# Moving the later encoder transposes and most router transposes off the tensor engine, with an ordered sync-queue wrapper and rescheduled clears

A Trainium2 kernel in Tile, reviewed for correctness before it was run.

## The reference

~~~python
import numpy as np
import jax
import jax.numpy as jnp
def _softmax(x, axis=-1):
    return jax.nn.softmax(x, axis=axis)
def _gelu(x):
    return jax.nn.gelu(x, approximate=True)
def _silu(x):
    return jax.nn.silu(x)
def _sigmoid(x):
    return jax.nn.sigmoid(x)
def _layernorm(x, axis=-1, eps=1e-05):
    m = jnp.mean(x, axis=axis, keepdims=True)
    v = jnp.var(x, axis=axis, keepdims=True)
    return (x - m) / jnp.sqrt(v + eps)
def _scatter_add(tgt, idx, src, axis=0):
    return tgt.at[idx].add(src)
def _segment_sum(src, seg, n):
    return jax.ops.segment_sum(src, seg, n)
kernel_name = 'mk_decoder_preln_d1_seqx_r8_c8e0a4'
def setup_inputs(seed: int=0):
    np.random.seed(seed)
    _w = jnp.asarray
    def _rec_inputs():
        import jax
        import jax.numpy as jnp
        _rk = jax.random.key(seed)
        x = -7.109e-05 + 0.9999 * jax.random.normal(jax.random.fold_in(_rk, 1), (32, 128, 128), jnp.float32)
        _lenS = 128 - jax.random.randint(jax.random.fold_in(_rk, 7), (32,), 0, max(1, 128 // 4) + 1, jnp.int32)
        _lenS2 = 128 - jax.random.randint(jax.random.fold_in(_rk, 8), (32,), 0, max(1, 128 // 4) + 1, jnp.int32)
        _ctx_768P = jax.random.normal(jax.random.fold_in(_rk, 11), (32, 16, 96), jnp.float32)
        _ctx_768c = jax.random.dirichlet(jax.random.fold_in(_rk, 511), 0.3 * jnp.ones((16,), jnp.float32), (32, 128))
        _ctx_768t = jnp.einsum('bsk,bkd->bsd', _ctx_768c, _ctx_768P)
        _ctx_768t = _ctx_768t * jax.lax.rsqrt(jnp.mean(jnp.square(_ctx_768t)) + 1e-12) * 0.953939
        ctx_768 = 0.000486113 + 1.00014 * (_ctx_768t + 0.3 * jax.random.normal(jax.random.fold_in(_rk, 611), (32, 128, 96), jnp.float32))
        return (x, ctx_768)
    x, ctx_768 = _rec_inputs()
    def _L0_attn_setup():
        import jax, jax.numpy as jnp
        import numpy as np
        B, N, HID = (8, 512, 128)
        HEADS = 16
        D = HID // HEADS
        LN_EPS = 1e-05
        key = jax.random.key(seed)
        ks = jax.random.split(key, 8)
        s = 1.0 / np.sqrt(HID)
        x = jax.random.normal(ks[0], (B, N, HID), dtype=jnp.float32)
        Wh = jax.random.uniform(ks[1], (HID, HID), jnp.float32, -s, s)
        Wq = jax.random.uniform(ks[2], (HID, HID), jnp.float32, -s, s)
        Wk = jax.random.uniform(ks[3], (HID, HID), jnp.float32, -s, s)
        Wv = jax.random.uniform(ks[4], (HID, HID), jnp.float32, -s, s)
        Wo = jax.random.uniform(ks[5], (HID, HID), jnp.float32, -s, s)
        bh = jax.random.uniform(ks[6], (HID,), jnp.float32, -s, s)
        bq = jnp.zeros((HID,), jnp.float32)
        bk = jnp.zeros((HID,), jnp.float32)
        bv = jnp.zeros((HID,), jnp.float32)
        bo = jax.random.uniform(ks[7], (HID,), jnp.float32, -s, s)
        beta = jnp.full((HID,), 0.1, jnp.float32)
        ln_w = jnp.ones((HID,), jnp.float32)
        ln_b = jnp.zeros((HID,), jnp.float32)
        return {'x': x, 'Wh': Wh, 'bh': bh, 'Wq': Wq, 'bq': bq, 'Wk': Wk, 'bk': bk, 'Wv': Wv, 'bv': bv, 'beta': beta, 'ln_w': ln_w, 'ln_b': ln_b, 'Wo': Wo, 'bo': bo}
    _L0_attn_all = _L0_attn_setup()
    _L0_attn_in = {k: v for k, v in _L0_attn_all.items() if k in ('Wh', 'bh', 'Wq', 'bq', 'Wk', 'bk', 'Wv', 'bv', 'beta', 'ln_w', 'ln_b', 'Wo', 'bo')}
    del _L0_attn_all
    def _L0_xattn_setup():
        import jax, jax.numpy as jnp
        import numpy as np
        HEADS = 16
        DIM_HEAD = 64
        key = jax.random.key(seed)
        ks = jax.random.split(key, 8)
        B, S, D = (16, 512, 128)
        K, DE = (77, 96)
        inner = HEADS * DIM_HEAD
        hidden_states = jax.random.normal(ks[0], (B, S, D), dtype=jnp.float32)
        encoder_hidden_states = jax.random.normal(ks[1], (B, K, DE), dtype=jnp.float32)
        sc_q = 1.0 / np.sqrt(D)
        sc_kv = 1.0 / np.sqrt(DE)
        sc_o = 1.0 / np.sqrt(inner)
        Wq = jax.random.normal(ks[2], (D, inner), dtype=jnp.float32) * sc_q
        Wk = jax.random.normal(ks[3], (DE, inner), dtype=jnp.float32) * sc_kv
        Wv = jax.random.normal(ks[4], (DE, inner), dtype=jnp.float32) * sc_kv
        Wo = jax.random.normal(ks[5], (inner, D), dtype=jnp.float32) * sc_o
        bo = jax.random.normal(ks[6], (D,), dtype=jnp.float32) * 0.01
        return {'hidden_states': hidden_states, 'encoder_hidden_states': encoder_hidden_states, 'Wq': Wq, 'Wk': Wk, 'Wv': Wv, 'Wo': Wo, 'bo': bo}
    _L0_xattn_all = _L0_xattn_setup()
    _L0_xattn_in = {k: v for k, v in _L0_xattn_all.items() if k in ('Wq', 'Wk', 'Wv', 'Wo', 'bo')}
    del _L0_xattn_all
    def _L0_ffn_setup():
        import jax, jax.numpy as jnp
        import numpy as np
        H = 128
        I = 256
        E = 8
        B, S = (2, 128)
        def _swiglu(x, wg, wu, wd):
            return jax.nn.silu(x @ wg) * (x @ wu) @ wd
        key = jax.random.key(seed)
        ks = jax.random.split(key, 8)
        sc_h = 1.0 / np.sqrt(H)
        sc_i = 1.0 / np.sqrt(I)
        return {'hidden_states': jax.random.normal(ks[0], (B, S, H), jnp.float32), 'gate_w': jax.random.normal(ks[1], (H, E), jnp.float32) * sc_h, 'sh_gate': jax.random.normal(ks[2], (H, I), jnp.float32) * sc_h, 'sh_up': jax.random.normal(ks[3], (H, I), jnp.float32) * sc_h, 'sh_down': jax.random.normal(ks[4], (I, H), jnp.float32) * sc_i, 'rt_gate': jax.random.normal(ks[5], (E, H, I), jnp.float32) * sc_h, 'rt_up': jax.random.normal(ks[6], (E, H, I), jnp.float32) * sc_h, 'rt_down': jax.random.normal(ks[7], (E, I, H), jnp.float32) * sc_i}
    _L0_ffn_all = _L0_ffn_setup()
    _L0_ffn_in = {k: v for k, v in _L0_ffn_all.items() if k in ('gate_w', 'sh_gate', 'sh_up', 'sh_down', 'rt_gate', 'rt_up', 'rt_down')}
    del _L0_ffn_all
    return {'x': x, 'ctx_768': ctx_768, 'L0_attn_Wh': _L0_attn_in['Wh'], 'L0_attn_bh': _L0_attn_in['bh'], 'L0_attn_Wq': _L0_attn_in['Wq'], 'L0_attn_bq': _L0_attn_in['bq'], 'L0_attn_Wk': _L0_attn_in['Wk'], 'L0_attn_bk': _L0_attn_in['bk'], 'L0_attn_Wv': _L0_attn_in['Wv'], 'L0_attn_bv': _L0_attn_in['bv'], 'L0_attn_beta': _L0_attn_in['beta'], 'L0_attn_ln_w': _L0_attn_in['ln_w'], 'L0_attn_ln_b': _L0_attn_in['ln_b'], 'L0_attn_Wo': _L0_attn_in['Wo'], 'L0_attn_bo': _L0_attn_in['bo'], 'L0_xattn_Wq': _L0_xattn_in['Wq'], 'L0_xattn_Wk': _L0_xattn_in['Wk'], 'L0_xattn_Wv': _L0_xattn_in['Wv'], 'L0_xattn_Wo': _L0_xattn_in['Wo'], 'L0_xattn_bo': _L0_xattn_in['bo'], 'L0_ffn_gate_w': _L0_ffn_in['gate_w'], 'L0_ffn_sh_gate': _L0_ffn_in['sh_gate'], 'L0_ffn_sh_up': _L0_ffn_in['sh_up'], 'L0_ffn_sh_down': _L0_ffn_in['sh_down'], 'L0_ffn_rt_gate': _L0_ffn_in['rt_gate'], 'L0_ffn_rt_up': _L0_ffn_in['rt_up'], 'L0_ffn_rt_down': _L0_ffn_in['rt_down']}
def reference(x, ctx_768, L0_attn_Wh, L0_attn_bh, L0_attn_Wq, L0_attn_bq, L0_attn_Wk, L0_attn_bk, L0_attn_Wv, L0_attn_bv, L0_attn_beta, L0_attn_ln_w, L0_attn_ln_b, L0_attn_Wo, L0_attn_bo, L0_xattn_Wq, L0_xattn_Wk, L0_xattn_Wv, L0_xattn_Wo, L0_xattn_bo, L0_ffn_gate_w, L0_ffn_sh_gate, L0_ffn_sh_up, L0_ffn_sh_down, L0_ffn_rt_gate, L0_ffn_rt_up, L0_ffn_rt_down):
    import jax
    import jax.numpy as jnp
    def _L0_attn_ref(x, Wh, bh, Wq, bq, Wk, bk, Wv, bv, beta, ln_w, ln_b, Wo, bo):
        import jax, jax.numpy as jnp
        import numpy as np
        B, N, HID = (8, 512, 128)
        HEADS = 16
        D = HID // HEADS
        LN_EPS = 1e-05
        b, n, _ = x.shape
        h = x @ Wh + bh
        q = jax.nn.sigmoid(x @ Wq + bq).reshape(b, n, D, HEADS)
        k = jax.nn.sigmoid(x @ Wk + bk).reshape(b, n, D, HEADS)
        v = (x @ Wv + bv).reshape(b, n, D, HEADS)
        kv = jnp.einsum('bndh,bnmh->bdmh', k, v)
        num = jnp.einsum('bndh,bdmh->bnmh', q, kv)
        k_sum = jnp.einsum('bndh->bdh', k)
        den = jnp.einsum('bndh,bdh->bnh', q, k_sum)[:, :, None, :]
        attn = (num / den).reshape(b, n, HEADS * D)
        mu = jnp.mean(attn, axis=-1, keepdims=True)
        var = jnp.var(attn, axis=-1, keepdims=True)
        ln = (attn - mu) * jax.lax.rsqrt(var + LN_EPS) * ln_w + ln_b
        gated = ln * (h + beta)
        out = jax.nn.relu(gated @ Wo + bo)
        return out
    def _L0_xattn_ref(hidden_states, encoder_hidden_states, Wq, Wk, Wv, Wo, bo):
        import jax, jax.numpy as jnp
        import numpy as np
        HEADS = 16
        DIM_HEAD = 64
        B, S, D = hidden_states.shape
        K = encoder_hidden_states.shape[1]
        H, Dh = (HEADS, DIM_HEAD)
        scale = 1.0 / np.sqrt(Dh)
        q = hidden_states @ Wq
        k = encoder_hidden_states @ Wk
        v = encoder_hidden_states @ Wv
        q = q.reshape(B, S, H, Dh).transpose(0, 2, 1, 3)
        k = k.reshape(B, K, H, Dh).transpose(0, 2, 1, 3)
        v = v.reshape(B, K, H, Dh).transpose(0, 2, 1, 3)
        scores = jnp.einsum('bhsd,bhkd->bhsk', q, k) * scale
        probs = jax.nn.softmax(scores, axis=-1)
        out = jnp.einsum('bhsk,bhkd->bhsd', probs, v)
        out = out.transpose(0, 2, 1, 3).reshape(B, S, H * Dh)
        out = out @ Wo + bo
        return out
    def _L0_ffn_ref(hidden_states, gate_w, sh_gate, sh_up, sh_down, rt_gate, rt_up, rt_down):
        import jax, jax.numpy as jnp
        import numpy as np
        H = 128
        I = 256
        E = 8
        B, S = (2, 128)
        def _swiglu(x, wg, wu, wd):
            return jax.nn.silu(x @ wg) * (x @ wu) @ wd
        b, s, h = hidden_states.shape
        x = hidden_states.reshape(-1, h)
        logits = x @ gate_w
        top_val = jnp.max(logits, axis=-1, keepdims=True)
        top_id = jnp.argmax(logits, axis=-1)
        score = jax.nn.sigmoid(top_val)
        xs = x * score
        g = jnp.einsum('th,ehi->eti', xs, rt_gate)
        u = jnp.einsum('th,ehi->eti', xs, rt_up)
        act = jax.nn.silu(g) * u
        y = jnp.einsum('eti,eih->eth', act, rt_down)
        onehot = jax.nn.one_hot(top_id, E, dtype=x.dtype)
        routed = jnp.einsum('eth,te->th', y, onehot)
        shared = _swiglu(x, sh_gate, sh_up, sh_down)
        return (shared + routed).reshape(b, s, h)
    x = x + _L0_attn_ref(_layernorm(x, axis=-1), L0_attn_Wh, L0_attn_bh, L0_attn_Wq, L0_attn_bq, L0_attn_Wk, L0_attn_bk, L0_attn_Wv, L0_attn_bv, L0_attn_beta, L0_attn_ln_w, L0_attn_ln_b, L0_attn_Wo, L0_attn_bo)
    x = x + _L0_xattn_ref(_layernorm(x, axis=-1), ctx_768, L0_xattn_Wq, L0_xattn_Wk, L0_xattn_Wv, L0_xattn_Wo, L0_xattn_bo)
    x = x + _L0_ffn_ref(_layernorm(x, axis=-1), L0_ffn_gate_w, L0_ffn_sh_gate, L0_ffn_sh_up, L0_ffn_sh_down, L0_ffn_rt_gate, L0_ffn_rt_up, L0_ffn_rt_down)
    return x
_drawn_inputs = setup_inputs
def setup_inputs(seed=0):
    import zlib
    import numpy as np
    out = dict(_drawn_inputs(seed))
    spreads = {'L0_attn_bq': (0.0, 2.0),
     'L0_attn_bk': (0.0, 2.0),
     'L0_attn_bv': (0.0, 0.1),
     'L0_attn_beta': (0.10000000149011612, 0.6),
     'L0_attn_ln_w': (1.0, 0.2),
     'L0_attn_ln_b': (0.0, 0.1)}
    factors = {'L0_attn_Wq': 4.618}
    for name, (base, spread) in spreads.items():
        noise = np.random.default_rng([zlib.crc32(name.encode()), seed]).standard_normal(out[name].shape)
        drawn = base * np.exp(spread * noise) if base else spread * noise
        out[name] = jnp.asarray(drawn.astype(out[name].dtype))
    for name, factor in factors.items():
        out[name] = (out[name] * factor).astype(out[name].dtype)
    return out
~~~

## The kernel before

This version passed the check below.

Parts that the change does not touch are left out, as marked.

~~~python
from contextlib import ExitStack
import concourse.bass as bass
import concourse.tile as tile
from concourse import mybir
from concourse.masks import make_identity, make_upper_triangular
from concourse._compat import with_exitstack
from concourse.bass_primitives import RegisterHandles
from concourse.expressions import RuntimeValue
F32 = mybir.dt.float32
I32 = mybir.dt.int32
U32 = mybir.dt.uint32
AF = mybir.ActivationFunctionType
ALU = mybir.AluOpType
AX = mybir.AxisListType
P = 128
EPS = 1e-5
class InTurn:
    def __init__(self, tc, engine):
        self.tc, self.engine, self.on = tc, engine, False
        self.last, self.transfers = None, []
    def __getattr__(self, name):
        def issue(*operands, **more):
            transfer = name.endswith("dma_start")
            behind = [] if self.last is None else [self.last]
            if not transfer:
                behind += self.transfers
            with ExitStack() as turn:
                if self.on:
                    for one in behind:
                        turn.enter_context(self.tc.issue_after(one.ins))
                made = getattr(self.engine, name)(*operands, **more)
            if transfer:
                self.transfers.append(made)
            else:
                self.last, self.transfers = made, []
            return made
        return issue
@with_exitstack
def kernel_body(
    ctx: ExitStack,
    tc: tile.TileContext,
    x: bass.AP,
    enc: bass.AP,
    a_wh: bass.AP,
    a_bh: bass.AP,
# ... lines 46 to 69 left out
):
    nc = tc.nc
    B, S, D = x.shape
    DE = enc.shape[2]
    INNER = c_wq.shape[1]
    NE, _, FF = rt_gate.shape
    HA = 16
    DA = D // HA
    HX = 16
    DH = INNER // HX
    NJ = INNER // P
    GT = 4
    NG = B // GT
    GW = GT * S
    NC = FF // P
    CAP = B * S
    NT = B * S // P + NE - 1
    XROW = D + 4
    QSCALE = 1.0 / float(DH) ** 0.5
    const = ctx.enter_context(tc.tile_pool(name="const", bufs=1))
    small = ctx.enter_context(tc.tile_pool(name="small", bufs=4))
    dram = ctx.enter_context(
        tc.tile_pool(name="dram", bufs=1, space=bass.MemoryType.DRAM)
    )
    ps_mm = ctx.enter_context(
        tc.tile_pool(name="ps_mm", bufs=4, space=bass.MemoryType.PSUM)
    )
    pairs_part = ctx.enter_context(ExitStack())
    ps_pair = pairs_part.enter_context(
        tc.tile_pool(name="ps_pair", bufs=1, space=bass.MemoryType.PSUM)
# ... lines 100 to 102 left out
    def pair(side, name):
        return ps_pair.tile([P, 2, 512], F32, tag=f"pair{side}", name=name)
    def bank(name):
        pool = singles[handed["n"] // 4 % len(singles)]
        handed["n"] += 1
        return pool.tile([P, 512], F32, tag="mm", name=name)
    xg = []
    def load_x(g, *queues):
        t = const.tile([P, GT, D], F32, tag=f"x{g}", name=f"x{g}")
# ... lines 112 to 121 left out
    ident = const.tile([P, P], F32, tag="ident", name="ident")
    make_identity(nc, ident)
    nhalf = const.tile([P, GT], F32, tag="nhalf", name="nhalf")
    nc.gpsimd.memset(nhalf, -0.5)
    inv_e = const.tile([P, GT], F32, tag="inv_e", name="inv_e")
    nc.gpsimd.memset(inv_e, 0.36787944117144233)
    onesP = const.tile([P, P], F32, tag="onesP", name="onesP")
    nc.gpsimd.memset(onesP, 1.0)
    behind = const.tile([P, P], F32, tag="behind", name="behind")
    make_upper_triangular(nc, behind, 1.0, diag=False)
    nc.gpsimd.tensor_tensor(behind, behind, onesP, ALU.subtract)
    zero8 = const.tile([P, NE], F32, tag="zero8", name="zero8")
    nc.gpsimd.memset(zero8, 0.0)
    same = {}
    for k in (GT // 2, GT):
        same[k] = const.tile([P, NE * k], F32, tag=f"same{k}", name=f"same{k}")
        nc.gpsimd.memset(same[k], 1.0)
        nc.gpsimd.memset(same[k].rearrange("p (e t) -> p e t", t=k)[:, :, 0], 0.0)
    region = const.tile([P, NE], F32, tag="region", name="region")
    for e in range(NE):
        nc.gpsimd.memset(region[:, e : e + 1], float(e * CAP))
    roundup = const.tile([P, NE], F32, tag="roundup", name="roundup")
    for e in range(NE):
        nc.gpsimd.memset(roundup[:, e : e + 1], float(e * CAP - (P - 1)))
    tileno = const.tile([P, NT], F32, tag="tileno", name="tileno")
# ... lines 147 to 153 left out
    tilerow = const.tile([P, NT], F32, tag="tilerow", name="tilerow")
# ... lines 155 to 161 left out
    rank = const.tile([P, NE], F32, tag="rank", name="rank")
    for e in range(NE):
        nc.gpsimd.memset(rank[:, e : e + 1], float(NE - e))
    hsel = const.tile([P, HA], F32, tag="hsel", name="hsel")
    hmask = const.tile([P, D + HA], F32, tag="hmask", name="hmask")
    second_part = ctx.enter_context(ExitStack())
    pb = second_part.enter_context(tc.tile_pool(name="pb", bufs=3))
    pe = second_part.enter_context(tc.tile_pool(name="pe", bufs=2))
    pq = second_part.enter_context(tc.tile_pool(name="pq", bufs=8))
    first_part = ctx.enter_context(ExitStack())
    wa = first_part.enter_context(tc.tile_pool(name="wa", bufs=1))
    wq_a = wa.tile([P, D], F32, tag="wq_a", name="wq_a")
    wkv_a = wa.tile([P, 2 * D], F32, tag="wkv_a", name="wkv_a")
    bkv_r = wa.tile([P, 2 * D], F32, tag="bkv_r", name="bkv_r")
# ... lines 176 to 179 left out
    nc.scalar.dma_start(out=wq_a, in_=a_wq)
    def column(src, name, queue):
        t = wa.tile([P, 1], F32, tag=name, name=name)
        queue.dma_start(out=t, in_=src.rearrange("(p o) -> p o", o=1))
        return t
    bq_c = column(a_bq, "bq_c", nc.scalar)
    eg_of = {}
    def load_e(g):
        if g < NG:
            t = pe.tile([P, GT, DE], F32, tag="eg", name=f"eg{g}")
            nc.sync.dma_start(
                out=t, in_=enc[g * GT : (g + 1) * GT].rearrange("b s d -> s b d")
            )
            eg_of[g] = t
    load_e(0)
    wk_x = const.tile([DE, INNER], F32, tag="wk_x", name="wk_x")
    load_x(1, nc.sync)
    for k in range(2):
        half = slice(k * INNER // 2, (k + 1) * INNER // 2)
        nc.sync.dma_start(out=wk_x[:, half], in_=c_wk[:, half])
    wh_a = wa.tile([P, D], F32, tag="wh_a", name="wh_a")
    nc.sync.dma_start(out=wh_a, in_=a_wh)
    bh_c = column(a_bh, "bh_c", nc.sync)
    beta_c = column(a_beta, "beta_c", nc.sync)
    lnw_c = column(a_lnw, "lnw_c", nc.sync)
    lnb_c = column(a_lnb, "lnb_c", nc.sync)
    wo_a = wa.tile([P, D], F32, tag="wo_a", name="wo_a")
    nc.sync.dma_start(out=wo_a, in_=a_wo)
    bo_a = wa.tile([P, D], F32, tag="bo_a", name="bo_a")
    nc.sync.dma_start(out=bo_a, in_=a_bo.partition_broadcast(P))
    hb_c = wa.tile([P, 1], F32, tag="hb_c", name="hb_c")
    def late_constants():
# ... lines 212 to 218 left out
    wq_x = const.tile([P, INNER], F32, tag="wq_x", name="wq_x")
    nc.sync.dma_start(out=wq_x, in_=c_wq)
    wv_x = const.tile([DE, INNER], F32, tag="wv_x", name="wv_x")
    nc.sync.dma_start(out=wv_x, in_=c_wv)
    wo_x = const.tile([P, NJ, D], F32, tag="wo_x", name="wo_x")
    nc.sync.dma_start(out=wo_x, in_=c_wo.rearrange("(j p) d -> p j d", p=P))
    bo_x = const.tile([P, D], F32, tag="bo_x", name="bo_x")
    nc.sync.dma_start(out=bo_x, in_=c_bo.partition_broadcast(P))
    load_e(1)
    for g in range(2, NG):
        load_x(g, nc.sync)
    gw_f = const.tile([P, NE], F32, tag="gw_f", name="gw_f")
    nc.sync.dma_start(out=gw_f, in_=gate_w)
    wg_f = const.tile([P, FF], F32, tag="wg_f", name="wg_f")
    wu_f = const.tile([P, FF], F32, tag="wu_f", name="wu_f")
    wd_f = const.tile([P, NC, D], F32, tag="wd_f", name="wd_f")
    NROW = NE * CAP + 8 * P
    xsort = dram.tile([NROW, XROW], F32, tag="xsort", name="xsort")
    ytok = dram.tile([B * S + 8 * P, D], F32, tag="ytok", name="ytok")
    pa = first_part.enter_context(tc.tile_pool(name="pa", bufs=2))
    def load_ffn():
        nc.sync.dma_start(out=wg_f, in_=sh_gate)
        nc.sync.dma_start(out=wu_f, in_=sh_up)
        nc.sync.dma_start(out=wd_f, in_=sh_down.rearrange("(c p) h -> p c h", p=P))
    zeros = const.tile([P, 4, XROW], F32, tag="zeros", name="zeros")
    nc.gpsimd.memset(zeros, 0.0)
    nc.gpsimd.memset(zeros[:, :, D], 1.0e6)
    nobody = const.tile([P, 8], F32, tag="nobody", name="nobody")
# ... lines 247 to 253 left out
    tokno = const.tile([P, NG, GT], F32, tag="tokno", name="tokno")
    nc.gpsimd.iota(
        tokno,
        [[GT * S, NG], [S, GT]],
        base=0,
        channel_multiplier=1,
# ... lines 260 to 262 left out
    def clear_sorted(g):
        n = GT * S
        first = [e * CAP + g * n for e in range(NE)]
        if g == NG - 1:
            first += range(NE * CAP, NROW, n)
        for r in first:
            ins = nc.sync.dma_start(
                out=xsort[r : r + n].rearrange("(p k) d -> p k d", p=P), in_=zeros
            )
            for put in sorted_by:
                tc.declare_no_dep(ins.ins, put.ins, reason="those rows lie in front")
            cleared_by.append(ins)
    def unordered(ins, done, why):
        for other in done:
            tc.declare_no_dep(ins.ins, other.ins, reason=why)
        done.append(ins)
    sorted_by, stored_by = [], []
    pe_, dve, act_, pool_ = (
        InTurn(tc, e) for e in (nc.tensor, nc.vector, nc.scalar, nc.gpsimd)
    )
    def moments(name):
        stats = small.tile([P, GT, 6], F32, tag="stats", name=f"st_{name}")
        mv = small.tile([P, GT, 2], F32, tag="mv", name=f"mv_{name}")
        return stats, mv
    def moment(src, of, t):
        dve.bn_stats(of[0][:, t, :], src[:, t, :])
        dve.bn_aggr(of[1][:, t, :], of[0][:, t, :])
    def deviation(of, name, part=slice(0, GT)):
        var = small.tile([P, GT], F32, tag="var", name=f"var_{name}")
        dve.tensor_scalar(var[:, part], of[1][:, part, 1], EPS, None, ALU.add)
        rstd = small.tile([P, GT], F32, tag="rstd", name=f"rstd_{name}")
        pool_.tensor_tensor(rstd[:, part], var[:, part], nhalf[:, part], ALU.pow)
        return of[1], rstd
    def statistics(src, name, part=slice(0, GT)):
        of = moments(name)
        for t in range(part.start, part.stop):
            moment(src, of, t)
        return deviation(of, name, part)
    def normalized(src, of, pool, name, part=slice(0, GT)):
        mv, rstd = of
        xn = pool.tile([P, GT, D], F32, tag="xn", name=f"xn_{name}")
        for t in range(part.start, part.stop):
            dve.tensor_scalar(
                xn[:, t, :],
                src[:, t, :],
                mv[:, t, 0:1],
                rstd[:, t : t + 1],
                ALU.subtract,
                ALU.mult,
            )
        return xn
    def transposed(src, n, rows, name, ps=None, first=0):
        ps = bank(name) if ps is None else ps
        for t in range(first, first + n):
            pe_.transpose(ps[0:rows, t * P : (t + 1) * P], src[:, t, :], ident)
        return ps
    side = {"now": None}
    def spot(fixed):
        return fixed if side["now"] is None else side["now"]
    W = D + HA
    def attention(g, fixed=None):
        def ours(name):
            return pair(spot(fixed), name)
        xr = xg[g]
        yield "S1"
        of = statistics(xr, f"a{g}")
        yield "M1"
        xn = normalized(xr, of, pa, f"a{g}")
        yield "P1"
        ps = transposed(xn, GT, P, "", ours(f"xnTp_a{g}")[:, 0])
        yield "E2"
        xnT = pa.tile([P, GW], F32, tag="xnT", name=f"xnT_a{g}")
        act_.copy(xnT, ps)
        kv = pa.tile([P, GT, 2 * D + HA], F32, tag="kv", name=f"kv_a{g}")
        pool_.memset(kv[:, :, 2 * D : 2 * D + HA], 1.0)
        yield "P2"
        kvps = []
        kv2 = ours(f"kvp{g}")
        for a in range(2):
            kvp = kv2[:, a].rearrange("p (t c) -> p t c", t=2)
            for t in range(2):
                rows = slice((2 * a + t) * S, (2 * a + t + 1) * S)
                pe_.matmul(
                    kvp[:, t, :], lhsT=xnT[:, rows], rhs=wkv_a, start=True, stop=True
                )
            kvps.append(kvp)
        qp = bank(f"qp{g}")
        pe_.matmul(qp, lhsT=wq_a, rhs=xnT, start=True, stop=True)
        yield "E3"
        for a in range(2):
            dve.tensor_tensor(
# ... lines 354 to 358 left out
        ks = pa.tile([P, GT, D], F32, tag="ks", name=f"ks_a{g}")
        qT = pa.tile([P, GW], F32, tag="qT", name=f"qT_a{g}")
        if g == 0:
            act_.activation(ks, kv[:, :, 0:D], AF.Sigmoid)
        act_.activation(qT, qp, AF.Sigmoid, bias=bq_c)
        if g != 0:
            act_.activation(ks, kv[:, :, 0:D], AF.Sigmoid)
        yield "P1"
        stps = []
        st2 = ours(f"stp{g}")
        for a in range(2):
            stp = st2[:, a, 0 : 2 * W].rearrange("p (t c) -> p t c", t=2)
            for t in range(2):
                pe_.matmul(
                    stp[:, t, :],
                    lhsT=ks[:, 2 * a + t, :],
# ... lines 375 to 380 left out
        st = pa.tile([P, GT, W], F32, tag="st", name=f"st_a{g}")
        for a in range(2):
# ... lines 383 to 387 left out
            )
        yield "P2"
        nds = []
        nd4 = ours(f"ndp{g}")
        for a in range(2):
            nd2 = nd4[:, a, 0 : 2 * W].rearrange("p (b w) -> p b w", b=2)
            for b in range(2):
                t = 2 * a + b
                pe_.matmul(
                    nd2[:, b, :],
                    lhsT=qT[:, t * S : (t + 1) * S],
# ... lines 399 to 402 left out
            nds.append(nd2)
        yield "E3"
        rden = small.tile([P, 2, 2, HA], F32, tag="rden", name=f"rden{g}")
        att = pa.tile([P, GT, D], F32, tag="att", name=f"att{g}")
        for a in range(2):
            dve.reciprocal(rden[:, a], nds[a][:, :, D:W])
            dve.tensor_tensor(
                att[:, 2 * a : 2 * a + 2, :].rearrange("p b (m h) -> p b m h", h=HA),
                nds[a][:, :, 0:D].rearrange("p b (m h) -> p b m h", h=HA),
                rden[:, a].unsqueeze(2).to_broadcast([P, 2, DA, HA]),
                ALU.mult,
            )
        yield "S1"
        of = statistics(att, f"n{g}")
        yield "M1"
        an = normalized(att, of, pa, f"n{g}")
        yield "P1"
        hl = ours(f"hlp{g}")
        hp = hl[:, 0]
        pe_.matmul(hp, lhsT=wh_a, rhs=xnT, start=True, stop=True)
        lnp = transposed(an, GT, P, "", hl[:, 1])
        yield "E2"
        lnT = pa.tile([P, GW], F32, tag="lnT", name=f"lnT{g}")
        act_.activation(lnT, lnp, AF.Identity, bias=lnb_c, scale=lnw_c)
        gT = pa.tile([P, GW], F32, tag="gT", name=f"gT{g}")
        dve.scalar_tensor_tensor(gT, hp, hb_c, lnT, ALU.add, ALU.mult)
        yield "P2"
        oe = ours(f"oep{g}")
        op = oe[:, 0]
        op4 = op.rearrange("p (t c) -> p t c", t=GT)
        for t in range(GT):
            pe_.matmul(
                op4[:, t, :],
                lhsT=gT[:, t * S : (t + 1) * S],
# ... lines 437 to 439 left out
            )
        if g not in eT_of:
            ep = transposed(eg_of[g], GT, DE, "", oe[:, 1])
        yield "E3"
        turned = None
        if g not in eT_of:
            eT_of[g] = pe.tile([DE, GW], F32, tag="eT", name=f"eT{g}")
            turned = act_.copy(eT_of[g], ep[0:DE, :])
            load_e(g + 2)
        ob = pa.tile([P, GT, D], F32, tag="ob", name=f"ob{g}")
        made = dve.tensor_tensor(
            ob, op4, bo_a.unsqueeze(1).to_broadcast([P, GT, D]), ALU.add
        )
        if turned is not None:
            tc.declare_no_dep(made.ins, turned.ins, reason="both read, other banks")
        dve.scalar_tensor_tensor(xr, ob, 0.0, xr, ALU.max, ALU.add)
    x3T = {}
    counted = {"n": region}
    steps = [(g, s, b) for g in range(NG) for s in range(2) for b in range(GT)]
    eT_of, xnT_of, qk_of, asked = {}, {}, {}, set()
    def encoder(g, evict):
        eT = pe.tile([DE, GW], F32, tag="eT", name=f"eT{g}")
        eT_of[g] = eT
        evict(eT, transposed(eg_of[g], GT, DE, f"eTp{g}")[0:DE, :])
        load_e(g + 2)
    def prologue(g, fixed=None):
        xr = xg[g]
        yield "S1"
        of = moments(f"b{g}")
        for t in range(GT):
            if g == 1 and t == GT // 2:
                yield "S3"
            moment(xr, of, t)
        of = deviation(of, f"b{g}")
        yield "M1"
        xn = normalized(xr, of, pe, f"b{g}")
        yield "P1"
        ps = pair(spot(fixed), f"xnTp_b{g}")
        xp = transposed(xn, GT, P, "", ps[:, 0])
        yield "E2"
        xnT_of[g] = pe.tile([P, GW], F32, tag="xnT", name=f"xnT_b{g}")
        act_.copy(xnT_of[g], xp)
        pool_.tensor_tensor(
            xr, xr, bo_x.unsqueeze(1).to_broadcast([P, GT, D]), ALU.add
        )
    def keys(g, s, j, evict):
        cols = slice((4 * s + j) * P, (4 * s + j + 1) * P)
        t = pq.tile([P, 2, GW], F32, tag="qk", name=f"qk{g}_{s}_{j}")
        kp = bank(f"xkp{g}_{s}_{j}")
        pe_.matmul(kp, lhsT=wk_x[:, cols], rhs=eT_of[g], start=True, stop=True)
        evict(t[:, 1, :], kp)
        qk_of[g, s, j] = t
    def queries(g, s, j):
        cols = slice((4 * s + j) * P, (4 * s + j + 1) * P)
        asked.add((g, s, j))
        qp = bank(f"xqp{g}_{s}_{j}")
        pe_.matmul(qp, lhsT=wq_x[:, cols], rhs=xnT_of[g], start=True, stop=True)
        act_.activation(qk_of[g, s, j][:, 0, :], qp, AF.Copy, scale=QSCALE)
    v_of, sc_of, pr_of, sums_of, prT_of, oT_of = {}, {}, {}, {}, {}, {}
    def values(k):
        g, s, b = steps[k]
        vp = bank(f"vp{k}")
        pe_.matmul(
            vp,
            lhsT=eT_of[g][:, b * S : (b + 1) * S],
            rhs=wv_x[:, s * 512 : (s + 1) * 512],
            start=True,
            stop=True,
        )
        v_of[k] = pb.tile([P, 512], F32, tag="v", name=f"v{k}")
        dve.tensor_copy(v_of[k], vp)
    def scores(k):
        g, s, b = steps[k]
        rows = slice(b * S, (b + 1) * S)
        sc = pair(k % 2, f"sc{k}")
        for j in range(4):
            for p in range(2):
                half = slice(p * DH, (p + 1) * DH)
                pe_.matmul(
                    sc[:, p, j * P : (j + 1) * P],
                    lhsT=qk_of[g, s, j][half, 0, rows],
                    rhs=qk_of[g, s, j][half, 1, rows],
                    start=True,
                    stop=True,
                )
        sc_of[k] = sc
    def largest(k):
        sc = sc_of[k]
        nmax = small.tile([P, 8], F32, tag="nmax", name=f"nmax{k}")
# ... lines 529 to 535 left out
        pr_of[k] = pb.tile([P, 2, 4, P], F32, tag="pr", name=f"pr{k}")
        sums_of[k] = small.tile([P, 8], F32, tag="sums", name=f"sums{k}")
        sc_of[k] = sc, nmax
    def exponentials(k):
        sc, nmax = sc_of.pop(k)
        for p in range(2):
            for j in range(4):
                act_.activation(
                    pr_of[k][:, p, j, :],
                    sc[:, p, j * P : (j + 1) * P],
# ... lines 546 to 549 left out
    def divide(k):
        pr = pr_of[k].rearrange("p a j k -> p (a j) k")
        rs = small.tile([P, 8], F32, tag="rs", name=f"rs{k}")
        dve.reciprocal(rs, sums_of.pop(k))
        pool_.tensor_tensor(
            pr, pr, rs.unsqueeze(2).to_broadcast([P, 8, P]), ALU.mult
        )
    def turn(k):
        pr = pr_of.pop(k)
        prT = pb.tile([P, 2, 512], F32, tag="prT", name=f"prT{k}")
        dve.tensor_copy(prT[:, 0, :], transposed(pr[:, 0], 4, P, f"prTa{k}"))
        act_.copy(prT[:, 1, :], transposed(pr[:, 1], 4, P, f"prTb{k}"))
        prT_of[k] = prT
    def mix(k):
        av = bank(f"avp{k}")
        v, prT = v_of.pop(k), prT_of.pop(k)
        for j in range(4):
            for p in range(2):
                h = 2 * j + p
                pe_.matmul(
                    av[p * DH : (p + 1) * DH, j * P : (j + 1) * P],
                    lhsT=v[:, h * DH : (h + 1) * DH],
# ... lines 572 to 575 left out
        oT_of[k] = pb.tile([P, 4, S], F32, tag="oT", name=f"oT{k}")
        dve.tensor_copy(oT_of[k].rearrange("p j s -> p (j s)"), av)
    def project(k):
        g, s, b = steps[k]
        oT, xr = oT_of.pop(k), xg[g]
        yp = bank(f"xyp{k}")
        for j in range(4):
            pe_.matmul(
                yp[:, 0:D],
                lhsT=oT[:, j, :],
                rhs=wo_x[:, 4 * s + j, :],
                start=(j == 0),
# ... lines 588 to 590 left out
    def router(g, part=slice(0, GT)):
        t0, n = part.start, part.stop - part.start
        name = f"{g}" if n == GT else f"{g}_{t0}"
        yield "S2"
        of = statistics(xg[g], f"c{name}", part)
        yield "M1"
        x3 = normalized(xg[g], of, pe, f"c{name}", part)
        yield "P1"
        ps = transposed(x3, n, P, f"x3Tp{name}", first=t0)
        yield "E2"
        if t0 == 0:
            x3T[g] = const.tile([P, GW], F32, tag=f"x3T{g}", name=f"x3T{g}")
        xt = x3T[g]
        act_.copy(xt[:, t0 * S : (t0 + n) * S], ps[:, t0 * S : (t0 + n) * S])
        yield "P2"
        lp = bank(f"lp{name}")
        for t in range(n):
            pe_.matmul(
                lp[:, t * NE : (t + 1) * NE],
                lhsT=xt[:, (t0 + t) * S : (t0 + t + 1) * S],
                rhs=gw_f,
                start=True,
                stop=True,
            )
        yield "E3"
        lg = lp[:, 0 : n * NE].rearrange("p (t e) -> p t e", e=NE)
        if n == GT:
            lg = small.tile([P, n, NE], F32, tag="lg", name=f"lg{name}")
            dve.tensor_copy(lg.rearrange("p t e -> p (t e)"), lp[:, 0 : n * NE])
        yield "S1"
        top = small.tile([P, n], F32, tag=f"top_{n}", name=f"top{name}")
        dve.tensor_reduce(top, lg, AX.X, ALU.max)
        eq = small.tile([P, n, NE], F32, tag=f"eq_{n}", name=f"eq{name}")
# ... lines 624 to 626 left out
        rk = small.tile([P, n, NE], F32, tag=f"rk_{n}", name=f"rk{name}")
        dve.tensor_tensor(
            rk, eq, rank.unsqueeze(1).to_broadcast([P, n, NE]), ALU.mult
        )
        first = small.tile([P, n], F32, tag=f"first_{n}", name=f"first{name}")
        dve.tensor_reduce(first, rk, AX.X, ALU.max)
        oh = small.tile([P, NE, n], F32, tag=f"oh_{n}", name=f"oh{name}")
        dve.tensor_tensor(
            oh.rearrange("p e t -> p t e"),
            rk,
            first.unsqueeze(2).to_broadcast([P, n, NE]),
            ALU.is_equal,
        )
        en = small.tile([P, n], F32, tag=f"en_{n}", name=f"en{name}")
        pool_.tensor_tensor(en, inv_e[:, 0:n], top, ALU.pow)
        xs = pe.tile([P, GT, XROW], F32, tag="xs", name=f"xs{name}")
        row = small.tile([P, n], U32, tag=f"row_{n}", name=f"row{name}")
        def scored():
            en1 = small.tile([P, n], F32, tag=f"en1_{n}", name=f"en1{name}")
            dve.tensor_scalar(en1, en, 1.0, None, ALU.add)
            score = small.tile([P, n], F32, tag=f"score_{n}", name=f"score{name}")
            dve.reciprocal(score, en1)
            pool_.memset(xs[:, part, D:XROW], 0.0)
            dve.tensor_copy(xs[:, part, D], tokno[:, g, part])
            dve.tensor_tensor(
                xs[:, part, 0:D],
                x3[:, part],
                score.unsqueeze(2).to_broadcast([P, n, D]),
                ALU.mult,
            )
        def count():
            ohf = oh.rearrange("p e t -> p (e t)")
            cp = bank(f"cp{name}")
            pe_.matmul(cp[:, 0 : n * NE], lhsT=behind, rhs=ohf, start=True, stop=True)
            pe_.matmul(
                cp[:, n * NE : 2 * n * NE], lhsT=onesP, rhs=ohf, start=True, stop=True
            )
            return cp
        def placed(cp):
            upto = small.tile([P, NE, n], F32, tag=f"upto_{n}", name=f"upto{name}")
            dve.tensor_tensor_scan(
# ... lines 668 to 670 left out
                0.0,
                ALU.mult,
                ALU.add,
            )
            earlier = counted["n"]
            counted["n"] = small.tile([P, NE], F32, tag="count", name=f"count{name}")
            dve.tensor_tensor(counted["n"], upto[:, :, n - 1], earlier, ALU.add)
            pos = small.tile([P, NE, n], F32, tag=f"pos_{n}", name=f"pos{name}")
# ... lines 679 to 688 left out
            rowno = small.tile([P, n], F32, tag=f"rowno_{n}", name=f"rowno{name}")
# ... lines 690 to 711 left out
    table = const.tile([P, NT + 1], I32, tag="table", name="table")
    experts = const.tile([P, NT + 1], I32, tag="experts", name="experts")
    def plan():
        n = small.tile([P, NE], I32, tag="n", name="n_all")
        dve.tensor_tensor(n, counted["n"], roundup, ALU.subtract)
        need = small.tile([P, NE], I32, tag="need", name="need")
# ... lines 718 to 720 left out
        cum = small.tile([P, NE], F32, tag="cum", name="cum")
        dve.tensor_tensor_scan(cum, need, zero8, 0.0, ALU.add, ALU.add)
        left = small.tile([P, NE], F32, tag="left", name="left")
        dve.tensor_scalar(left, need, -float(P), float(CAP), ALU.mult, ALU.add)
        yield
        past = const.tile([P, NT, NE - 1], F32, tag="past", name="past")
# ... lines 727 to 732 left out
        away = const.tile([P, NT, NE - 1], F32, tag="away", name="away")
# ... lines 734 to 739 left out
        gone = small.tile([P, NT], F32, tag="gone", name="gone")
# ... lines 741 to 744 left out
        which = small.tile([P, NT], F32, tag="which", name="which")
# ... lines 746 to 750 left out
    def hidden(g, c):
# ... lines 752 to 760 left out
        if c == 0:
            act_of[g] = pools["g"].tile(
                [P, NC, GW], F32, tag="act", name=f"act{g}", bufs=3
            )
        sl = pools["g"].tile([P, GW], F32, tag="sl", name=f"sl{g}_{c}")
# ... lines 766 to 810 left out
    def finish():
        if begun:
            for _ in begun.pop(0)[1]:
                pass
    def numbers(ap, engine):
        loads, got = nc.values_load_multi_w_load_instructions(
            ap,
# ... lines 818 to 823 left out
    SURE = NT - 4
# ... lines 825 to 832 left out
    def fetch(i, n):
# ... lines 834 to 837 left out
        for k, at in enumerate(firsts[0:n]):
            xt = pools["w"].tile([P, XROW], F32, tag="xt", name=f"xt{i + k}", bufs=NT)
            get = nc.sync.dma_start(out=xt, in_=xsort[bass.ds(at, P), :])
            for put in cleared_by + sorted_by:
                tc.add_manual_dep(
# ... lines 843 to 850 left out
    ENGINES = {
# ... lines 852 to 855 left out
    places = {name: [] for name in ENGINES}
    def learn(n, names=("pe", "dve", "act")):
        for name in names:
            engine, kind = ENGINES[name]
# ... lines 860 to 866 left out
    def routed(i, xt):
        wt = pools["w"].tile([P, 2 * FF], F32, tag="wt", name=f"wt{i}")
# ... lines 869 to 875 left out
        xT = pools["c"].tile([P, P], F32, tag="xT", name=f"xT{i}")
# ... lines 877 to 888 left out
        sl = pools["c"].tile([P, NC, P], F32, tag="rsl", name=f"rsl{i}")
        act_.activation(sl, gu[:, 0:NC, :], AF.Silu)
        act = pools["c"].tile([P, NC, P], F32, tag="ract", name=f"ract{i}", bufs=5)
# ... lines 892 to 896 left out
        for c in range(NC):
            pe_.matmul(
                yp[:, 0:D],
                lhsT=act[:, c, :],
                rhs=pools["down"].rearrange("p e c d -> p (e c d)")[
                    :, c * D : c * D + (NE - 1) * FF + D
                ][:, bass.ds(places["pe"][i], D)],
                start=(c == 0),
                stop=(c == NC - 1),
            )
        yt = pools["c"].tile([P, D], F32, tag="yt", name=f"yt{i}", bufs=8)
        dve.tensor_copy(yt, yp[:, 0:D])
        at = rows[:, i : i + 1]
        dve.tensor_tensor(
            at, xt[:, D : D + 1], nobody[:, i % 8 : i % 8 + 1], ALU.min
        )
        put = pool_.indirect_dma_start(
            out=ytok,
            out_offset=bass.IndirectOffsetOnAxis(ap=at, axis=0),
            in_=yt,
            in_offset=None,
        )
        unordered(put, stored_by, "every token is in one tile")
    def gather(g, queue):
        yg = pools["w"].tile([P, GT, D], F32, tag="yg", name=f"yg{g}", bufs=NG)
        get = queue.dma_start(
            out=yg,
            in_=ytok[g * GW : (g + 1) * GW].rearrange("(b s) d -> s b d", s=S),
        )
        for put in stored_by:
            tc.add_manual_dep(
                get.ins,
                put.ins.name,
                mybir.DependencyInfo(
                    mybir.DependencyClass.Sync, mybir.DependencyReason.DATA
                ),
                reason="the group's tokens",
            )
        return yg
    def store(g, queue, of=slice(0, GT)):
        queue.dma_start(
# ... lines 938 to 941 left out
    def whole_experts(pool, name, of):
        pools[name] = pool.tile([P, NE * FF], F32, tag=name, name=name, bufs=1)
        nc.sync.dma_start(
            out=pools[name].rearrange("p (e i) -> p e i", e=NE),
            in_=of.rearrange("e h i -> h e i"),
        )
    beside = []
    HEAD = NG - 4
    def begin(work, then=None):
        beside.append([next(work), work, then])
    def place(*which):
        for at in which:
            for one in list(beside):
                if one[0] == at:
                    one[0] = next(one[1], None)
                    if one[0] is None:
                        beside.remove(one)
                        if one[2] is not None:
                            begin(one[2]())
    for engine in (pe_, dve, act_, pool_):
        engine.on = True
    def whole(g):
        yield from attention(g, g)
        yield from prologue(g, g)
    def key(k):
        keys(0, k // 4, k % 4, act_.copy)
    def busy(n):
        spare = bank("spare")
        for _ in range(n):
            pe_.matmul(spare[:, 0:P], lhsT=ident, rhs=ident, start=True, stop=True)
    one, two = whole(0), whole(1)
    next(one), next(two)
    busy(8)
    next(one)
    late_constants()
    encoder(0, act_.copy)
    busy(4)
    next(one)
# ... lines 980 to 1015 left out
    for j in range(4):
        queries(0, 0, j)
    next(two)
    beside.append(["M1", two, None])
    n = len(steps)
    for a in range(0, n, 2):
        both = (a, a + 1)
        scores(a)
        scores(a + 1)
        largest(a)
        place("S1")
        if a:
            mix(a - 2)
            mix(a - 1)
        place("S3")
        largest(a + 1)
        exponentials(a)
        for k in both:
            if k + GT < n and steps[k + GT] not in asked:
                queries(*steps[k + GT])
        place("M1")
        divide(a)
        if a:
            project(a - 2)
            project(a - 1)
            if a % 8 == 2 and 2 < a < n - 8 or a == n - 8:
                begin(router(steps[a - 1 if a == n - 8 else a - 3][0]))
        for k in both:
            if k not in v_of:
                values(k)
        side["now"] = 0
        place("P1")
        if a >= n - 4:
            within["pair"] = 0
            products()
        exponentials(a + 1)
        place("E1")
        divide(a + 1)
        place("E2")
        if a == n - 2:
            next(begun[0][1])
        if a == 0:
            for k in (GT + 2, GT + 3):
                queries(*steps[k])
        for k in both:
            if k + GT + 2 < n and steps[k + GT + 2] not in qk_of:
                keys(*steps[k + GT + 2], act_.copy)
            if k == a:
                turn(a)
        if a == 0:
            values(2)
        if a == n - 2:
            early = router(NG - 1, slice(0, GT // 2))
            next(early)
            next(early)
        place("S2", "M2")
        side["now"] = 1
        place("P2")
        if a >= n - 6:
            within["pair"] = 1
            products()
        place("E3")
        if a == n - 2:
            next(begun[1][1])
            finish()
        while begun and a < n - 2:
            finish()
        turn(a + 1)
        if a == 0:
            place("S1")
        if a % 8 == 2:
            clear_sorted(a // 8)
            g = a // 8 + 2
            if g < NG:
                begin(attention(g), lambda g=g: prologue(g))
        if a == 12:
            load_ffn()
        if a == n - 8:
            first_part.close()
            pools["g"] = ctx.enter_context(tc.tile_pool(name="pg", bufs=2, side="right"))
            pools["c"] = ctx.enter_context(tc.tile_pool(name="pc", bufs=4, side="right"))
            pd = ctx.enter_context(tc.tile_pool(name="pd", bufs=1, side="right"))
            pools["down"] = pd.tile([P, NE, NC, D], F32, tag="wdr", name="wdr")
            for c in range(NC):
                nc.sync.dma_start(
                    out=pools["down"][:, :, c],
                    in_=rt_down[:, c * P : (c + 1) * P, :].rearrange("e p d -> p e d"),
                )
            whole_experts(pd, "up", rt_up)
            pieces += [
                (g, down(g) if c is None else hidden(g, c))
                for g, c in (
                    (0, 0), (0, 1), (1, 0), (1, 1), (2, 0), (2, 1), (0, None),
# ... lines 1109 to 1111 left out
    EXPERTS = 20
    pairs_part.close()
    singles.append(
        ctx.enter_context(
            tc.tile_pool(name="ps_more", bufs=4, space=bass.MemoryType.PSUM)
# ... lines 1117 to 1119 left out
    within["pair"] = None
    late = router(NG - 1, slice(GT // 2, GT))
    next(early)
    mix(n - 2)
# ... lines 1124 to 1131 left out
    project(n - 1)
    place("M2")
    assert not beside
    next(late)
    next(late)
# ... lines 1137 to 1173 left out
    pools["w"] = ctx.enter_context(tc.tile_pool(name="pw", bufs=4, reuse_waits="tile"))
    whole_experts(pools["w"], "gate", rt_gate)
    rows = const.tile([P, NT], U32, tag="rows", name="rows")
    TOGETHER = 13
# ... lines 1178 to 1180 left out
    AHEAD = 3
# ... lines 1182 to 1186 left out
    learn(EXPERTS, ("pe",))
    def tiles(first, end):
        going = []
        for i in range(first, end + 7):
# ... lines 1191 to 1220 left out
    got = {g: gather(g, nc.sync) for g in range(NG)}
    def added(g, engine):
        engine.tensor_tensor(xg[g], xg[g], got[g], ALU.add)
    def stored(g, engine):
        added(g, engine)
        store(g, nc.sync)
# ... lines 1227 to 1254 left out
_INS = [
# ... lines 1256 to 1263 left out
_OUTS = [((32, 128, 128), "float32")]
def kernel(**inputs):
# ... lines 1266 to 1272 left out
    for name in _INS:
        a = _np.ascontiguousarray(inputs[name])
        arrays[f"in_{name}_dram"] = a
        args.append(nc.dram_tensor(f"in_{name}_dram", a.shape, _mybir.dt.from_np(a.dtype), kind="ExternalInput").ap())
    for i, (shape, dtype) in enumerate(_OUTS):
        dt = _mybir.dt.from_np(_np.dtype(dtype))
        args.append(nc.dram_tensor(f"out_{i}_dram", shape, dt, kind="ExternalOutput").ap())
# ... lines 1280 to 1285 left out
~~~

## The change

The kernel takes transpose work off TensorE and PSUM eviction work off ScalarE in the pipelined middle part. Encoder groups 2 and up are loaded already transposed, one batch per DMA. For router groups 0 to 5, the normalized activations are turned by VectorE 32x32 block transposes, and a DRAM round trip then rearranges the blocks. A strict `InTurn` wrapper keeps these sync-queue transfers in program order, and the clears, the first query evictions and the second iteration's stages are moved to balance the engines.

~~~diff
--- before.py
+++ after.py
@@ -14,14 +14,14 @@
 AX = mybir.AxisListType
 P = 128
 EPS = 1e-5
 class InTurn:
-    def __init__(self, tc, engine):
-        self.tc, self.engine, self.on = tc, engine, False
+    def __init__(self, tc, engine, strict=False):
+        self.tc, self.engine, self.on, self.strict = tc, engine, False, strict
         self.last, self.transfers = None, []
     def __getattr__(self, name):
         def issue(*operands, **more):
-            transfer = name.endswith("dma_start")
+            transfer = name.endswith("dma_start") and not self.strict
             behind = [] if self.last is None else [self.last]
             if not transfer:
                 behind += self.transfers
             with ExitStack() as turn:
@@ -182,11 +182,19 @@
         t = wa.tile([P, 1], F32, tag=name, name=name)
         queue.dma_start(out=t, in_=src.rearrange("(p o) -> p o", o=1))
         return t
     bq_c = column(a_bq, "bq_c", nc.scalar)
-    eg_of = {}
-    def load_e(g):
-        if g < NG:
+    eg_of, eT_of = {}, {}
+    def load_e(g, b=0):
+        if 2 <= g < NG:
+            if b == 0:
+                t = pe.tile([DE, GT, S], F32, tag="eT", name=f"eT{g}", bufs=3)
+                eT_of[g] = t.rearrange("p b s -> p (b s)")
+            sp_.dma_start(
+                out=eT_of[g][:, b * S : (b + 1) * S],
+                in_=enc[g * GT + b].rearrange("s d -> d s"),
+            )
+        elif g < 2:
             t = pe.tile([P, GT, DE], F32, tag="eg", name=f"eg{g}")
             nc.sync.dma_start(
                 out=t, in_=enc[g * GT : (g + 1) * GT].rearrange("b s d -> s b d")
             )
@@ -265,9 +273,9 @@
         first = [e * CAP + g * n for e in range(NE)]
         if g == NG - 1:
             first += range(NE * CAP, NROW, n)
         for r in first:
-            ins = nc.sync.dma_start(
+            ins = sp_.dma_start(
                 out=xsort[r : r + n].rearrange("(p k) d -> p k d", p=P), in_=zeros
             )
             for put in sorted_by:
                 tc.declare_no_dep(ins.ins, put.ins, reason="those rows lie in front")
@@ -279,8 +287,9 @@
     sorted_by, stored_by = [], []
     pe_, dve, act_, pool_ = (
         InTurn(tc, e) for e in (nc.tensor, nc.vector, nc.scalar, nc.gpsimd)
     )
+    sp_ = InTurn(tc, nc.sync, strict=True)
     def moments(name):
         stats = small.tile([P, GT, 6], F32, tag="stats", name=f"st_{name}")
         mv = small.tile([P, GT, 2], F32, tag="mv", name=f"mv_{name}")
         return stats, mv
@@ -315,8 +324,22 @@
         ps = bank(name) if ps is None else ps
         for t in range(first, first + n):
             pe_.transpose(ps[0:rows, t * P : (t + 1) * P], src[:, t, :], ident)
         return ps
+    def begin_turning(src, name):
+        blocks = pb.tile([P, GT * D], F32, tag="oT", name=f"blocks_{name}")
+        dve.transpose(out=blocks, in_=src.rearrange("p t d -> p (t d)"))
+        there = dram.tile([P, GT * D], F32, tag="there", name=f"there_{name}", bufs=2)
+        sp_.dma_start(out=there, in_=blocks)
+        return there
+    def end_turning(there, out):
+        for j in range(D // 32):
+            sp_.dma_start(
+                out=out[32 * j : 32 * (j + 1), :].rearrange(
+                    "r (t i s) -> r t i s", t=GT, s=32
+                ),
+                in_=there.rearrange("(i r) (t j s) -> j r t i s", r=32, t=GT, s=32)[j],
+            )
     side = {"now": None}
     def spot(fixed):
         return fixed if side["now"] is None else side["now"]
     W = D + HA
@@ -442,11 +465,11 @@
             ep = transposed(eg_of[g], GT, DE, "", oe[:, 1])
         yield "E3"
         turned = None
         if g not in eT_of:
-            eT_of[g] = pe.tile([DE, GW], F32, tag="eT", name=f"eT{g}")
+            eT = pe.tile([DE, GT, S], F32, tag="eT", name=f"eT{g}", bufs=3)
+            eT_of[g] = eT.rearrange("p b s -> p (b s)")
             turned = act_.copy(eT_of[g], ep[0:DE, :])
-            load_e(g + 2)
         ob = pa.tile([P, GT, D], F32, tag="ob", name=f"ob{g}")
         made = dve.tensor_tensor(
             ob, op4, bo_a.unsqueeze(1).to_broadcast([P, GT, D]), ALU.add
         )
@@ -455,14 +478,13 @@
         dve.scalar_tensor_tensor(xr, ob, 0.0, xr, ALU.max, ALU.add)
     x3T = {}
     counted = {"n": region}
     steps = [(g, s, b) for g in range(NG) for s in range(2) for b in range(GT)]
-    eT_of, xnT_of, qk_of, asked = {}, {}, {}, set()
+    xnT_of, qk_of, asked = {}, {}, set()
     def encoder(g, evict):
-        eT = pe.tile([DE, GW], F32, tag="eT", name=f"eT{g}")
-        eT_of[g] = eT
+        eT = pe.tile([DE, GT, S], F32, tag="eT", name=f"eT{g}", bufs=3)
+        eT_of[g] = eT = eT.rearrange("p b s -> p (b s)")
         evict(eT, transposed(eg_of[g], GT, DE, f"eTp{g}")[0:DE, :])
-        load_e(g + 2)
     def prologue(g, fixed=None):
         xr = xg[g]
         yield "S1"
         of = moments(f"b{g}")
@@ -488,14 +510,17 @@
         kp = bank(f"xkp{g}_{s}_{j}")
         pe_.matmul(kp, lhsT=wk_x[:, cols], rhs=eT_of[g], start=True, stop=True)
         evict(t[:, 1, :], kp)
         qk_of[g, s, j] = t
-    def queries(g, s, j):
+    def queries(g, s, j, by=None):
         cols = slice((4 * s + j) * P, (4 * s + j + 1) * P)
         asked.add((g, s, j))
         qp = bank(f"xqp{g}_{s}_{j}")
         pe_.matmul(qp, lhsT=wq_x[:, cols], rhs=xnT_of[g], start=True, stop=True)
-        act_.activation(qk_of[g, s, j][:, 0, :], qp, AF.Copy, scale=QSCALE)
+        if by is None:
+            act_.activation(qk_of[g, s, j][:, 0, :], qp, AF.Copy, scale=QSCALE)
+        else:
+            by.tensor_scalar(qk_of[g, s, j][:, 0, :], qp, QSCALE, None, ALU.mult)
     v_of, sc_of, pr_of, sums_of, prT_of, oT_of = {}, {}, {}, {}, {}, {}
     def values(k):
         g, s, b = steps[k]
         vp = bank(f"vp{k}")
@@ -594,16 +619,24 @@
         yield "S2"
         of = statistics(xg[g], f"c{name}", part)
         yield "M1"
         x3 = normalized(xg[g], of, pe, f"c{name}", part)
-        yield "P1"
-        ps = transposed(x3, n, P, f"x3Tp{name}", first=t0)
-        yield "E2"
         if t0 == 0:
             x3T[g] = const.tile([P, GW], F32, tag=f"x3T{g}", name=f"x3T{g}")
         xt = x3T[g]
-        act_.copy(xt[:, t0 * S : (t0 + n) * S], ps[:, t0 * S : (t0 + n) * S])
-        yield "P2"
+        aside = g < NG - 2
+        if aside:
+            there = begin_turning(x3, f"c{name}")
+            yield "E2"
+            end_turning(there, xt)
+            yield "S2"
+            yield "P1"
+        else:
+            yield "P1"
+            ps = transposed(x3, n, P, f"x3Tp{name}", first=t0)
+            yield "E2"
+            act_.copy(xt[:, t0 * S : (t0 + n) * S], ps[:, t0 * S : (t0 + n) * S])
+            yield "P2"
         lp = bank(f"lp{name}")
         for t in range(n):
             pe_.matmul(
                 lp[:, t * NE : (t + 1) * NE],
@@ -611,9 +644,9 @@
                 rhs=gw_f,
                 start=True,
                 stop=True,
             )
-        yield "E3"
+        yield "E2" if aside else "E3"
         lg = lp[:, 0 : n * NE].rearrange("p (t e) -> p t e", e=NE)
         if n == GT:
             lg = small.tile([P, n, NE], F32, tag="lg", name=f"lg{name}")
             dve.tensor_copy(lg.rearrange("p t e -> p (t e)"), lp[:, 0 : n * NE])
@@ -957,9 +990,9 @@
                     if one[0] is None:
                         beside.remove(one)
                         if one[2] is not None:
                             begin(one[2]())
-    for engine in (pe_, dve, act_, pool_):
+    for engine in (pe_, dve, act_, pool_, sp_):
         engine.on = True
     def whole(g):
         yield from attention(g, g)
         yield from prologue(g, g)
@@ -1031,10 +1064,12 @@
         largest(a + 1)
         exponentials(a)
         for k in both:
             if k + GT < n and steps[k + GT] not in asked:
-                queries(*steps[k + GT])
-        place("M1")
+                queries(*steps[k + GT], by=dve if a == 0 else None)
+        apart = a == 2
+        if not apart:
+            place("M1")
         divide(a)
         if a:
             project(a - 2)
             project(a - 1)
@@ -1043,16 +1078,20 @@
         for k in both:
             if k not in v_of:
                 values(k)
         side["now"] = 0
-        place("P1")
+        if apart:
+            place("M1")
+        else:
+            place("P1")
         if a >= n - 4:
             within["pair"] = 0
             products()
         exponentials(a + 1)
         place("E1")
         divide(a + 1)
-        place("E2")
+        if not apart:
+            place("E2")
         if a == n - 2:
             next(begun[0][1])
         if a == 0:
             for k in (GT + 2, GT + 3):
@@ -1067,8 +1106,10 @@
         if a == n - 2:
             early = router(NG - 1, slice(0, GT // 2))
             next(early)
             next(early)
+        if apart:
+            place("P1", "E2")
         place("S2", "M2")
         side["now"] = 1
         place("P2")
         if a >= n - 6:
@@ -1082,10 +1123,15 @@
             finish()
         turn(a + 1)
         if a == 0:
             place("S1")
+        if a > 0:
+            load_e((a - 2) // 8 + 2, (a - 2) % 8 // 2)
+        if a == 2:
+            clear_sorted(0)
+        if a % 8 == 6 and a // 8 + 1 < NG:
+            clear_sorted(a // 8 + 1)
         if a % 8 == 2:
-            clear_sorted(a // 8)
             g = a // 8 + 2
             if g < NG:
                 begin(attention(g), lambda g=g: prologue(g))
         if a == 12:
~~~

## The check

The check is the build for the chip, then a run in the instruction-level simulator with its race detector on. The run must end, and the outputs must be finite and agree with the reference within bounds. The ways it can end:

A. it passes
B. a data race: two accesses to the same memory (SBUF, PSUM or DRAM) that nothing orders, a PSUM bank conflict among them
C. a semaphore race: a wait that different increments can meet, or an increment or clear that is not ordered with a wait and can change what the wait sees
D. deadlock or hang: instructions wait on each other for ever, whether the build finds the cycle, the simulator stops, or the run times out
E. NaN or inf turns up in an output or on the way
F. wrong values: finite, but they differ from the reference by more than the check allows
G. a read of memory that was never written or still holds another tile's data, or an access out of bounds
H. the build refuses the kernel: no space, an operand or instruction that the hardware rules do not allow, or a check of the builder such as low-precision accumulation
I. the chip stops the program with an error

## The review, before the run

With `NG = 8` and `GT = 4`, `n = 64` and `a` runs over 0, 2, …, 62.

**Router turn, indices.** The block transpose gives `blocks[32i+r, 128t+32j+s] = x3[32i+s, t, 32j+r]`. The read-back `"(i r) (t j s) -> j r t i s"` at `[j]` goes to `out[32j+r, 128t+32i+s]`. That is token `32i+s`, feature `32j+r`, so the layout is right. Four values of `j` write all 128 partitions by 512 columns, so no NaN is left in `x3T`.

**Router turn, ordering.** The DVE write of `blocks`, the store to `there`, four reads and the `lp` matmul are all ordinary tile accesses, so Tile orders them. `there` is used once per eight steps.

**`oT` slots.** `blocks` borrows tag `oT`, which has three slots. At `place("M1")`, `oT(a-2)` and `oT(a-1)` are live and `oT(a-3)` was released by the previous iteration's `project`. The third slot is free. Later `mix` tiles wait only on earlier instructions.

**`eT`.** `load_e((a - 2) // 8 + 2, (a - 2) % 8 // 2)` fills group 2 at a = 2, 4, 6, 8, and its keys start at a = 10. Group 7 fills at 42 to 48 and is needed at 50. Later calls give g ≥ 8 and fall through both branches. With three slots, eT3 starts at a = 10 and eT0's last reader is `values(7)` at a = 6. eT4 starts at 18 and eT1 ends at 14. Every site passes `bufs=3`. Group 1 still takes the PE path at the end of a = 0, before eT2's first write. Each DMA covers 96x128 elements, so the tile is fully written.

**`sp_` order.** With `strict`, every transfer follows `self.last`. Each one waits only on work earlier in program order, so the chain closes no cycle.

**Clears.** Group 0 is cleared at a = 2, and groups 1 to 7 at a = 6, 14, …, 54. All are earlier than or equal to the old times, so each group's puts still come later. Earlier groups' puts stay below row `g * 512` of each region, so `declare_no_dep` remains true.

**Router timing.** Group 0 runs S2 at a = 10, M1 and E2 at 12, P1 and E2 at 14, and S1 at 16, one iteration later than before. `x3` is therefore held longer in tag `xn`, which has two slots. The next allocations are the prologue at 18, released at its own P1, and the next router at 20. A slot is available even if the scoring ran late at 20, provided slots come from a free pool. Groups 6 and 7 keep the old path, so the tail is unchanged.

**a = 2.** Only the group 1 prologue is beside. M1 and then P1/E2 still run with `side["now"] = 0`. `pair0` passes from `sc2` to the prologue to `sc4` in order. `xnT_of[1]` exists before the queries at a = 4.

**Banks and operands.** `lp` holds one bank between P1 and E2, with no long chain between them. `by.tensor_scalar(..., QSCALE, None, ALU.mult)` reads one fp32 PSUM operand, which is legal.

**Space.** A 32-byte-padded count gives about 60.6 KB const, 10.2 small, 36.9 `pb`, 21.6 `pe`, 32.8 `pq`, 4.3 `wa` and 46.1 `pa`. That is about 212.5 KB (decimal) against 212,992 bytes, the 208 KiB usable figure on the Trainium skill's SBUF page. The extra `eT` slot seems to fit with a few hundred bytes left, which is thin. The later right-side pools look looser.

**DMA shapes.** The `end_turning` source has four dimensions: strides 512, 128, 16384, 1. Both sides carry the same [32, 4, 4, 32] shape. The encoder load is one element per descriptor, 12,288 per DMA and about 768 per engine. The skill's DMA page calls this slow but allowed, far under 65,535 per engine.

**Numerics.** Both new paths copy fp32 exactly.

The least trusted place is what the builder must accept: the four-dimension DMA in `end_turning`, and the SBUF left after the third `eT` slot.

A 71%, B 4%, C 1%, D 6%, E 1%, F 3%, G 3%, H 10%, I 1%

Forecast: A.

## The result

The version passed the check. It also gave the right result on a Trainium2 chip.

## Why

The evidence is one passing simulator run and one right result on a chip. No earlier try and no run with a part left out is shown, so what follows is read from the code, and every slip named below was not run.

**Round trip through DRAM.** The strict `sp_` wrapper uses `issue_after`, which adds edges that fix issue order only. What makes the read-back wait for the store is that `there` is an ordinary pool tile, so Tile sees `sp_.dma_start(out=there, in_=blocks)` and then the four reads of it. A `declare_no_dep` between those two would have removed that wait, and the reads could have returned old bytes.

**Layout.** The block transpose leaves feature `32j+r` of token `32i+s` at row `32i+r`, column `128t+32j+s`. The pattern `"(i r) (t j s) -> j r t i s"` moves it to row `32j+r`, column `128t+32i+s`. The `i` dimension steps 32 rows in a later dimension. That is legitimate on the DRAM side; an SBUF-side DMA pattern takes its partition from dim 0 alone. Reading `blocks` directly with the same pattern would have broken that rule. Swapping `i` and `j` would have given finite wrong logits.

**`oT` slots.** `begin_turning` borrows a slot of `oT` at "M1". By then `mix(a - 2)` and `mix(a - 1)` hold two of the three slots, and the earlier `project` calls of the previous trip have released the third. With two slots in `pb`, the VectorE transpose would have waited for `project(a - 2)`, which comes later in the code. Whether that stalls or locks up is not shown.

**`eT` slots and timing.** `load_e((a - 2) // 8 + 2, (a - 2) % 8 // 2)` fills group 2 at a = 2, 4, 6 and 8. `keys` first needs it at a = 10, through `steps[16]`. Group 3 starts at a = 10, after `values(7)` at a = 6 has ended group 0's use. At b = 0 `load_e` also enters `eT_of[g]`, before `begin(attention(g), ...)` in the same trip. So `if g not in eT_of` is false for groups 2 and up. Were that test true, attention would look up an `eg_of` entry that no longer exists.

**Clears.** Group 0 is cleared at a = 2, and `a % 8 == 6` with `a // 8 + 1` gives groups 1 to 7 at a = 6 to 54. None is later than before. Puts already made belong to lower groups and lie in front, so `declare_no_dep` stays true. Without the `+ 1` in the call alone, with the guard kept, group 7 and the tail rows would never have been cleared, and a fetch could have reached unwritten rows.

**The second trip.** At a = 2 only the group 1 prologue is beside when these stages run. "M1" moves to the old "P1" place, and `place("P1", "E2")` still runs before `side["now"] = 1`. So `xnT_of[1]` exists before a = 4 asks for `steps[8]`. Had "P1" and "E2" slipped to a = 4, that query would have come first and found no entry.

**Router.** Groups 0 to 5 take the new path. Group 0 runs "M1" and "E2" at a = 12, "P1" and "E2" at a = 14, and "S1" at a = 16.

**Not settled.** The run shows that SBUF space sufficed and that the builder took the four-dimension DMA. It does not show how many bytes were left. The late release of `x3` rests partly on lines left out.

## On a chip

A simulator pass alone may leave open whether the read-back of `there` really waits until the store has landed. The Trainium skill's DMA page says that one queue does not order two DMAs and that the full completion semaphore does, and how the race detector treats queue order is not shown. Here the chip run also gave the right result. That supports the waits Tile placed, without measuring their margin.

## The review in hindsight

The forecast was right. Two steps bear most on it. One was counting the `oT` slots trip by trip and the `eT` slots against real values of `a` ("eT3 starts at a = 10 and eT0's last reader is `values(7)` at a = 6"). The other was writing out the indices of the block transpose and its read-back.

Its ordering argument rested on the right mechanism: it credited Tile's tracking of `there`, and it used the `sp_` chain only to rule out a cycle.

Two points were left weaker than the rest. The space count ended at "seems to fit with a few hundred bytes left", which is an estimate and closes nothing. The `xn` argument carried the proviso "provided slots come from a free pool", and it had to allow for late scoring, since the scoring calls sit in lines left out. The forecast kept some weight on H and D for such doubts, which was fair.

## What to carry to other kernels

When transfers are moved into an issue-order chain, check separately what makes a dependent transfer wait for the data to land, because issue order on one queue does not do that. When a tile borrows another tag's slots or a load is spread over trips, list the first write and last read of each slot with real trip numbers. When a partition-block rearrangement goes by DMA, keep any later dimension that steps partitions on the DRAM side.
